# A change to a kernel

A Trainium2 kernel in raw Bass. Each change is traced through the code before it is run; then its result is given, and at the end why.

## The inputs

From the reference program:

~~~python
kernel_name = 'mk_pixart_seq_d2_seqx_r8_2d73e1'
~~~

The reference program's inputs, by name, type and shape:

~~~text
x: float32 [2, 512, 128]
cond_1024: float32 [2, 128]
ctx_1024: float32 [2, 77, 128]
L0_xcond_W_mod: float32 [128, 768]
L0_xcond_b_mod: float32 [768]
L0_xcond_W_qkv: float32 [128, 384]
L0_xcond_b_qkv: float32 [384]
L0_xcond_W_proj: float32 [128, 128]
L0_xcond_b_proj: float32 [128]
L0_xcond_W_qc: float32 [128, 128]
L0_xcond_b_qc: float32 [128]
L0_xcond_W_kvc: float32 [128, 256]
L0_xcond_b_kvc: float32 [256]
L0_xcond_W_cproj: float32 [128, 128]
L0_xcond_b_cproj: float32 [128]
L0_xcond_W_mlp1: float32 [128, 512]
L0_xcond_b_mlp1: float32 [512]
L0_xcond_W_mlp2: float32 [512, 128]
L0_xcond_b_mlp2: float32 [128]
L1_xcond_w_ada: float32 [128, 1152]
L1_xcond_b_ada: float32 [1152]
L1_xcond_w_qkv: float32 [128, 384]
L1_xcond_b_qkv: float32 [384]
L1_xcond_w_so: float32 [128, 128]
L1_xcond_b_so: float32 [128]
L1_xcond_w_q: float32 [128, 128]
L1_xcond_b_q: float32 [128]
L1_xcond_w_kv: float32 [128, 256]
L1_xcond_b_kv: float32 [256]
L1_xcond_w_co: float32 [128, 128]
L1_xcond_b_co: float32 [128]
L1_xcond_w_m1: float32 [128, 1024]
L1_xcond_b_m1: float32 [1024]
L1_xcond_w_m2: float32 [512, 128]
L1_xcond_b_m2: float32 [128]
~~~

## The kernel

This version passes the check below. Parts that the changes do not touch are left out, as marked.

~~~python
from contextlib import ExitStack
import numpy as np
import concourse.bass as bass
from concourse import mybir
ALU = mybir.AluOpType
ACT = mybir.ActivationFunctionType
F32 = mybir.dt.float32
BF16 = mybir.dt.bfloat16
AX_X = mybir.AxisListType.X
B, N, C, S = 2, 512, 128, 77
H, D = 16, 8
P = 128
NT = N // P
SHIFT, WIN = 32, 64
SCALE = float(np.float32(1.0) / np.sqrt(np.float32(D)))
EPS = 1e-6
BIG = 3.0e38
FAR = 1.0e30
ROWS = 9 * D
G = 4
NG = H // G
HH = 8
HEADS = B * H
UNITS = B * NG * NT
# ... lines 25 to 33 stand in the diff
SLOTS, DV = 16, D + 1
MODS = (6, 9)
HID = 512
NC_ = HID // P
VECS = {}
_at = 0
for _name, _n in (("L0_b_mod", 6), ("L0_b_qkv", 3), ("L0_b_proj", 1), ("L0_b_qc", 1), ("L0_b_kvc", 2),
                  ("L0_b_cproj", 1), ("L0_b_mlp1", 4), ("L0_b_mlp2", 1),
                  ("L1_b_ada", 9), ("L1_b_qkv", 3), ("L1_b_so", 1), ("L1_b_q", 1), ("L1_b_kv", 2),
                  ("L1_b_co", 1), ("L1_b_m1", 8), ("L1_b_m2", 1), ("cond", 2)):
    VECS[_name] = _at
    _at += _n
NV = _at
WIDE = ["L0_b_qkv", "L0_b_proj", "L0_b_kvc", "L0_b_cproj", "L0_b_mlp2",
# ... lines 48 to 54 left out
def rooms_in_turns():
    ring = {"M": ["M0", "M1"], "X": ["X0", "X1"], "W": ["W0", "W1"], "Y": ["X0", "X1", "M1"]}
    count, used, turn = {kind: 0 for kind in ring}, {}, {}
    def use(kind, *key):
        if kind in ring:
            room = ring[kind][count[kind] % len(ring[kind])]
            count[kind] += 1
        else:
            room = kind
        turn[key] = (room, used.get(room, 0))
        used[room] = used.get(room, 0) + 1
    use("M", "vecs")
    for n in range(2):
        use("W", "wide", n)
    use("M", "mods", 0)
    for layer in range(2):
        for b in range(B):
            if layer == 0:
                use("M", "lnT", 0, b)
        for b in range(B):
            if layer == 1 and b == 1:
                use("W", "lnT", 3, 1)
            use("M", "qkv", layer, b, "q")
            use("X", "qkv", layer, b, "k")
        if layer == 0:
            use("W", "wide", 2)
        for b in range(B):
            use("W", "qkv", layer, b, "v")
        if layer == 0:
# ... lines 84 to 87 left out
            for t in range(STEPS):
                j = t - LOOK - 1
                for q in range(NT):
                    if t < HEADS:
                        use("Y", "max", t, q)
                    if q < 2 and 0 <= t - LOOK < UNITS:
                        use("W", "sT", 0, t - LOOK, q)
                    if q == 1 and t % G == 0 and 1 <= t // G <= B * NG:
                        use("Y", "mT", 0, t // G - 1)
                    if q == 2 and j % NT == 0 and 0 <= j < UNITS:
                        use("M0", "pv", 0, j // NT)
                if t < 3:
                    use("M0", "gates", t)
                if t == 3:
                    use("M0", "mods", 1)
                if j > 0 and j % NT == 0:
                    use("Y", "pvT", 0, j // NT - 1)
                for at, key in ((T_OUT, ("oT", 0, 0)), (T_OUT + 2, ("out", 0, 0)),
                                (T_OUT + 5, ("lnT", 1, 0)), (T_OUT + 7, ("qc", 0, 0))):
# ... lines 107 to 139 stand in the diff
            if e % 2 == 0 and 1 <= e // 2 <= B * NT:
# ... lines 141 to 148 stand in the diff
                                  (ARRIVE[layer]["qc"], "W" if layer else "M1", ("qc", layer, 1)),
                                  (11, "M1", ("oT", 2 * layer + 1, 0)), (13, "M1", ("out", 3 * layer + 1, 0)),
                                  (15, "M1", ("lnT", 3 * layer + 2, 0))):
                if e == at:
                    use(room, *key)
            if e > HALVES:
                for c in (0, 1) if e == HALVES + 1 else (2, 3):
                    use("X", "mlp", layer, 0, c)
                    if layer == 1:
                        use("W", "mlpb", 0, c)
        use("M", "oT", 2 * layer + 1, 1)
        use("M", "out", 3 * layer + 1, 1)
        use("M", "out", 3 * layer + 2, 0)
        use("M", "lnT", 3 * layer + 2, 1)
        for c in range(NC_):
            use("X", "mlp", layer, 1, c)
            if layer == 1:
                use("W", "mlpb", 1, c)
        if layer == 0:
            use("W", "lnT", 3, 0)
# ... lines 169 to 171 left out
def build(nc, ins, out):
    with ExitStack() as ctx:
# ... lines 174 to 179 left out
        bank = {"X0": 0, "X1": 1, "W0": 2, "W1": 4, "M0": 6, "M1": 7}
# ... lines 181 to 211 left out
        W = {}
        early0 = sb("early0", [P, 2 * HH * S])
        early1 = sb("early1", [P, 2 * HH * S])
        W["wmod0"] = early0[:, 0:6 * C]
        W["wmod1"] = early1[:, 0:9 * C]
        for name, width in (("wqkv0", 3 * C), ("wproj", C), ("wqc0", C), ("wkv0", 2 * C),
# ... lines 218 to 220 left out
            W[name] = sb(name, [P, width])
# ... lines 222 to 226 left out
        for o, (name, chunks, _, gate) in enumerate(OUTS):
            for b in range(B):
                gw[o, b] = sb(f"gw{o}", [P, chunks * C]) if gate and b else W[name]
        ident = sb("ident", [P, P])
        mask16 = sb("mask16", [P, H])
# ... lines 232 to 250 left out
        kblk = sb("kblk", [P, B, H, S])
        vc = sb("vc", [S, 2, B, H, DV])
# ... lines 253 to 261 left out
        QS = [sb(f"QS{b}", [ROWS + 5, H, N], BF16) for b in range(B)]
        KS = [sb(f"KS{b}", [ROWS + 5, H, N], BF16) for b in range(B)]
        V = sb("V", [P, B, NT, H, DV])
        mx = sb("mx", [P, 3, G * NT])
        mxw = sb("mxw", [P, B, H, NT])
# ... lines 267 to 270 left out
        pcT = [big[0:S, :, :].rearrange("p k (h t) -> p k h t", h=H),
               QS[0][:, :, :].rearrange("p h t -> p (h t)").bitcast(F32).rearrange("p (k h t) -> p k h t", k=2, h=H)]
# ... lines 273 to 275 left out
        oT = res[:, :, 1, :]
# ... lines 277 to 284 left out
        scr_q = nc.dram_tensor("scr_q", [2, B, 3 * D, H * N], BF16, kind="Internal").ap()
        scr_k = nc.dram_tensor("scr_k", [2, B, 3, 3, D, H * N], BF16, kind="Internal").ap()
# ... lines 287 to 290 left out
        s_w = {n: sem(f"loaded_{n}") for n in W}
# ... lines 292 to 304 left out
        s_stat = each("ln_stats")
# ... lines 306 to 313 left out
        s_scr = each("scratch_written")
        s_stack = [each(f"stack_loaded{b}_", NG) for b in range(B)]
        s_ms = sem("max_split_steps")
        s_mrow = [sem("max_rows_loaded_a"), sem("max_rows_loaded_b")]
# ... lines 318 to 331 left out
        mT_turn = {("a", n): n for n in range(B * NG)}
        groups = [(b, g) for b in range(B) for g in range(NG)]
# ... lines 334 to 339 left out
        def load_w(eng, name, key):
            src = ins[key]
            dst = W[name][:, :]
# ... lines 343 to 354 left out
        def stack_traffic(sp, layer, b):
            sp.wait_ge(s_parts[b], 2 * layer + 2)
            sp.dma_start(scr_q[layer, b].rearrange("(j d) (h t) -> (d h) j t", j=3, h=H),
                         qp[:, b, :, :]).then_inc(s_scr[b], 16)
            for copy in range(3):
                sp.dma_start(scr_k[layer, b, :, copy].rearrange("i d (h t) -> (d h) i t", h=H),
                             kp[:, b, :, :]).then_inc(s_scr[b], 16)
            sp.wait_ge(s_scr[b], 64 * (layer + 1))
            for g in range(NG):
                w = G * N
                rows = scr_q[layer, b][:, g * w:(g + 1) * w]
                sp.dma_start(QS[b][0:ROWS, G * g:G * (g + 1), :],
                             bass.AP(rows.tensor, rows.offset, [[0, 3]] + [list(a) for a in rows.ap])
                             ).then_inc(s_stack[b][g], 16)
                sp.dma_start(KS[b][0:ROWS, G * g:G * (g + 1), :],
                             scr_k[layer, b].rearrange("i j d n -> (i j d) n")[:, g * w:(g + 1) * w]
                             ).then_inc(s_stack[b][g], 16)
        def max_rows(sp, layer, b, h0, nh, k, slot, sem_, done):
            sp.wait_ge(s_ms, done)
            n = nh * NT
            for j in range(3):
                sp.dma_start(QS[b][ROWS + j:ROWS + j + 1, h0:h0 + nh, :].rearrange("j h (i t) -> j (h i) t", t=P),
                             mparts[0:n, slot, j, :]).then_inc(sem_, 16)
        def pv_done(eng, k):
            n, kt = divmod(k, NT)
            if kt == NT - 1:
                wait_full(eng, "pv", 0, n)
            else:
                eng.wait_ge(s_pvd, n * (NT - 1) + kt + 1)
        def constant_rows(sp):
            sp.wait_ge(s_const, 10)
            for b in range(B):
                for stack, row, first, n in ((KS[b], krow, ROWS, 5), (QS[b], qrow, ROWS + 3, 2)):
                    for r in range(n):
                        sp.dma_start(stack[first + r:first + r + 1, :, :].rearrange("r h (i t) -> r (h i) t", t=P),
                                     row[:, r * P:(r + 1) * P].unsqueeze(1).broadcast_to([1, H * NT, P]))\
                            .then_inc(s_konst, 16)
        @block.sync
        def _(sp):
            load_x(sp, 0)
            load_w(sp, "wmod0", "L0_xcond_W_mod")
            load_x(sp, 1)
            load_w(sp, "wqkv0", "L0_xcond_W_qkv")
            sp.dma_start(ctxt[:, :, :], ins["ctx_1024"].rearrange("b s c -> s b c")).then_inc(s_ctx, 16)
            for name, key in (("wkv0", "W_kvc"), ("wproj", "W_proj"), ("wqc0", "W_qc"), ("wcproj", "W_cproj"),
                              ("wmlp1", "W_mlp1"), ("wmlp2", "W_mlp2")):
                load_w(sp, name, "L0_xcond_" + key)
            for name, key in (("wkv1", "w_kv"), ("wmod1", "w_ada"), ("wqkv1", "w_qkv")):
                load_w(sp, name, "L1_xcond_" + key)
            constant_rows(sp)
            for b in range(B):
                stack_traffic(sp, 0, b)
            for n, (b, g) in enumerate(groups):
                max_rows(sp, 0, b, G * g, G, n, n % 2, s_mrow[n % 2], 3 * (n + 1))
                if n == 0:
                    for name, key in (("wso", "w_so"), ("wqc1", "w_q"), ("wco", "w_co"), ("wm1", "w_m1"),
                                      ("wm2", "w_m2")):
# ... lines 412 to 420 stand in the diff
                             x[:, b, 0:NT - 1, :]).then_inc(s_out, 16)
                sp.dma_start(out[b, SHIFT + (NT - 1) * P:N, :], x[0:P - SHIFT, b, NT - 1, :]).then_inc(s_out, 16)
                sp.dma_start(out[b, 0:SHIFT, :], x[P - SHIFT:P, b, NT - 1, :]).then_inc(s_out, 16)
            sp.wait_ge(s_out, 16 * 3 * B)
        @block.gpsimd
        def _(pool):
            load_vecs(pool, s_vecs1, *(name for name in VECS if name[:2] == "L1"))
            pool.memset(ident[:, :], 0.0).then_inc(s_const, 1)
            pool.memset(mask16[:, :], 1.0).then_inc(s_const, 1)
            pool.wait_ge(s_const, 2)
            pool.affine_select(out=ident[:, :], in_=ident[:, :], compare_op=ALU.not_equal, fill=1.0, base=0,
                               pattern=[[-1, P]], channel_multiplier=1).then_inc(s_ident, 1)
            pool.affine_select(out=mask16[:, :], in_=mask16[:, :], compare_op=ALU.is_ge, fill=0.0, base=0,
                               pattern=[[-D, H]], channel_multiplier=1).then_inc(s_const, 1)
            pool.wait_ge(s_const, 3)
            pool.affine_select(out=mask16[:, :], in_=mask16[:, :], compare_op=ALU.is_ge, fill=0.0, base=D - 1,
                               pattern=[[D, H]], channel_multiplier=-1).then_inc(s_const, 1)
# ... lines 438 to 443 left out
            pool.memset(V[:, :, :, :, D:DV], 1.0).then_inc(s_ones, 1)
# ... lines 445 to 448 left out
            def permute_qk(layer):
                pool.wait_ge(s_w[f"wqkv{layer}"], 16)
                for n in range(2):
                    pool.tensor_copy(wqk[:, layer, n * C:(n + 1) * C].rearrange("p (d h) -> p d h", h=H),
                                     W[f"wqkv{layer}"][:, n * C:(n + 1) * C].rearrange("p (h d) -> p d h", d=D))\
# ... lines 454 to 460 left out
            def gate_outputs():
                for n, (name, chunks, row, gate) in enumerate(OUTS):
                    pool.wait_ge(s_w[name], 16)
                    for b in reversed(range(B)):
                        if gate:
# ... lines 466 to 469 left out
                            for c in range(chunks):
                                pool.tensor_tensor(gw[n, b][:, c * C:(c + 1) * C], W[name][:, c * C:(c + 1) * C],
# ... lines 472 to 486 left out
            def ctx_blocks(layer):
# ... lines 488 to 491 left out
                for b in range(B):
                    pool.tensor_tensor(kblk[:, b, :, :], kcT[:, layer, b, :].unsqueeze(1).broadcast_to([P, H, S]),
                                       mask16[:, :].unsqueeze(2).broadcast_to([P, H, S]), ALU.mult)\
# ... lines 495 to 542 left out
        def _(act):
# ... lines 544 to 546 left out
            def ln_out(n, b):
                ps = read_room(act, "lnT", n, b)
# ... lines 549 to 557 left out
                freed(ins_, "lnT", n, b)
            def k_out(layer, b):
# ... lines 560 to 562 left out
                if layer:
                    act.wait_ge(s_scr[b], 64)
# ... lines 565 to 568 left out
            def exp_sT(layer, u):
                if layer == 0 and u >= 2:
                    pv_done(act, u - 2)
                if layer == 1 and u >= 2:
                    wait_full(act, "pv", 1, u - 2)
                for half in range(2):
                    ps = read_room(act, "sT", layer, u, half)
                    freed(act.activation(pT[:, u % 2, 1024 * half:1024 * (half + 1)], ps, ACT.Exp),
                          "sT", layer, u, half)
            def pv_out(kind, layer, n):
                ps = read_room(act, kind, layer, n)
                if n >= 2:
                    wait_full(act, kind + "T", layer, n - 2)
                freed(act.activation(oraw[:, n % 2, :], ps, ACT.Copy), kind, layer, n)
            def oT_out(m, b):
                ps = read_room(act, "oT", m, b)
                ins_ = act.activation(oT[:, b, :], ps, ACT.Copy)
                freed(ins_, "oT", m, b)
            for layer in range(2):
# ... lines 588 to 611 left out
                        k = min(4, len(GATES) * B - 4 * n)
                        freed(act.activation(gates[:, 4 * n:4 * n + k, :],
                                             ps[:, 0:k * C].rearrange("p (k c) -> p k c", c=C), ACT.Copy), "gates", n)
                if layer == 0:
                    for j in range(UNITS):
                        exp_sT(0, j)
                        if j and j % NT == 0:
                            if j == NT:
                                for b in range(B):
                                    act.wait_ge(s_scr[b], 64)
                            pv_out("pv", 0, j // NT - 1)
                        if j == T_OUT - LOOK:
                            oT_out(0, 0)
                        if j == T_OUT + 5 - LOOK:
# ... lines 626 to 638 stand in the diff
                        wait_read(act, "sc", 0, e)
                        if e >= 2:
                            wait_full(act, "pT", 0, e - 2, 1)
                        act.activation(pr[:, k, :], sc[:, k, :], ACT.Exp).then_inc(s_ex, 1)
                    if layer == 1 and e < HALVES:
                        ps = read_room(act, "sc", 1, e)
                        if e >= 2:
                            act.wait_ge(s_diff, e - 1)
                            act.wait_ge(s_left, e - 1)
# ... lines 648 to 659 stand in the diff
                        if f >= 2:
                            wait_full(act, "pT", 1, f - 2, 1)
                        act.activation(pr[:, k, :], diff[:, k, :], ACT.Exp).then_inc(s_ex, 1)
                        act.wait_ge(s_left, f + 1)
                        if f >= 2:
                            act.wait_ge(s_pr, f - 1)
                        act.activation(taken[:, k, :], left[:, k, :], ACT.Exp, scale=-1.0, bias=negbig[:, 0:1])\
                            .then_inc(s_ex, 1)
                    f = e - 1 - layer
                    if 0 <= f < HALVES:
                        s = f // 2
                        if s >= 2 and f % 2 == 0:
                            wait_full(act, "pvc", layer, s - 2)
                        for part in range(2):
# ... lines 674 to 679 left out
                    if f >= 0 and f % 2 == 0 and f // 2 < B * NT:
                        pv_out("pvc", layer, f // 2)
                    if e == ARRIVE[layer]["oT"] + 1:
                        oT_out(2 * layer, 1)
                    if e == ARRIVE[layer]["lnT"] + 1:
# ... lines 685 to 705 left out
        def _(dve):
            state = {"rden": 0, "ms": 0}
            def ln_stats(n, b):
                if n:
                    wait_read(dve, "out", n - 1, b)
                    dve.wait_ge(s_hat[b], n)
                else:
                    dve.wait_ge(s_x[b], 48)
                for i in range(NT):
                    last = dve.bn_stats(stats[:, b, i, :], x[:, b, i, :])
                last.then_inc(s_stat[b], 1)
                dve.wait_ge(s_stat[b], n + 1)
                for i in range(NT):
                    last = dve.bn_aggr(mv[:, b, i, :], stats[:, b, i, :])
                last.then_inc(s_mv[b], 1)
                dve.wait_ge(s_mv[b], n + 1)
                dve.tensor_scalar(vareps[:, b, :], mv[:, b, :, 1], EPS, None, ALU.add).then_inc(s_ve[b], 1)
            def ln_norm(n, b):
                dve.wait_ge(s_rstd[b], n + 1)
                for i in range(NT):
                    last = dve.tensor_scalar(xhat[:, b, i, :], x[:, b, i, :], mv[:, b, i, 0:1], rstd[:, b, i:i + 1],
                                             ALU.subtract, ALU.mult)
                last.then_inc(s_hat[b], 1)
            def q_out(layer, b):
# ... lines 730 to 732 left out
                if layer:
                    dve.wait_ge(s_scr[b], 64)
# ... lines 735 to 743 left out
            def v_out(layer, b):
# ... lines 745 to 748 left out
                for i in range(NT):
                    ins_ = dve.tensor_tensor(V[:, b, i, :, 0:D],
                                             ps[:, i * C:(i + 1) * C].rearrange("p (h d) -> p h d", h=H),
                                             wide[:, BV[layer], :].rearrange("p (h d) -> p h d", d=D), ALU.add)
                freed(ins_, "qkv", layer, b, "v")
            def split_max(n, rows, key):
                k = state["ms"]
                slot = n % 2
                ps = read_room(dve, *key)[0:rows, 0:P]
                if n >= 2:
                    dve.wait_ge(s_mrow[slot], 48 * (n // 2))
                dve.tensor_scalar(mparts[0:rows, slot, 0, :], ps, -1.0, None, ALU.mult).then_inc(s_ms, 1)
                dve.wait_ge(s_ms, k + 1)
                ins_ = dve.scalar_tensor_tensor(out=mres[0:rows, :], in0=ps, scalar=-1.0,
                                                in1=mparts[0:rows, slot, 0, :], op0=ALU.mult, op1=ALU.subtract)
                freed(ins_, *key)
                wait_read(dve, *key)
                dve.tensor_copy(mparts[0:rows, slot, 1, :], mres[0:rows, :]).then_inc(s_ms, 1)
                dve.wait_ge(s_ms, k + 2)
                dve.tensor_tensor(mparts[0:rows, slot, 2, :], mres[0:rows, :], mparts[0:rows, slot, 1, :],
                                  ALU.subtract).then_inc(s_ms, 1)
                state["ms"] = k + 3
# ... lines 771 to 781 left out
            def residual(n, b):
                ps = read_room(dve, "out", n, b)
                dve.wait_ge(s_xb[b], n + 1)
                ins_ = dve.tensor_tensor(x[:, b, :, :], ps.rearrange("p (i c) -> p i c", c=C), x[:, b, :, :], ALU.add)
                freed(ins_, "out", n, b)
# ... lines 787 to 798 left out
            for b in range(B):
                ln_stats(0, b)
# ... lines 801 to 810 left out
            dve.tensor_copy(vecs_dh[:, :].rearrange("r (d h) -> r d h", h=H),
                            vecs[:, :].rearrange("r (h d) -> r d h", d=D)).then_inc(s_dh, 1)
            for b in range(B):
                ln_norm(0, b)
# ... lines 815 to 823 left out
            def qc_out(layer, b):
                c = VECS["L0_b_qc" if layer == 0 else "L1_b_q"]
                ps = read_room(dve, "qc", layer, b)
                freed(dve.tensor_scalar(qf[:, b, :], ps, cols[:, c:c + 1], SCALE, ALU.add, ALU.mult), "qc", layer, b)
            def reduce_window(b, i, half):
                ps = read_room(dve, "maxw", b, i, half)
                freed(dve.tensor_reduce(mxw[:, b, HH * half:HH * (half + 1), i],
                                        ps.rearrange("p (h k) -> p h k", k=WIN), AX_X, ALU.max), "maxw", b, i, half)
            def divide_window(u):
                b, i = steps[u]
                divide(("pvT", 1, u), o_view(b, i, 1, 0, H), 1, H)
# ... lines 835 to 840 left out
            for layer in range(2):
                if layer:
                    residual(2, 1)
                    ln_stats(3, 1)
                q_out(layer, 0)
                if layer:
                    ln_norm(3, 1)
# ... lines 848 to 863 left out
                if layer == 0:
                    for t in range(STEPS):
                        n, hh = divmod(t, G)
                        if t < HEADS and hh == 0 and n >= 3:
                            wait_full(dve, "mT", 0, n - 3)
                        for q in range(NT):
# ... lines 870 to 873 left out
                            if q == 1 and hh == 0 and 1 <= n <= B * NG:
                                split_max(n - 1, G * NT, ("mT", 0, n - 1))
                        if t == 3:
                            mod_out(1)
                        j = t - LOOK - 1
                        if j > 0 and j % NT == 0:
                            b, g = groups[j // NT - 1]
                            divide(("pvT", 0, j // NT - 1), o_view(b, 0, NT, G * g, G), NT, G)
                        if t == T_OUT + 2:
                            residual(0, 0)
                            ln_stats(1, 0)
                        if t == T_OUT + 3:
                            ln_norm(1, 0)
                        if t == T_OUT + 7:
                            qc_out(0, 0)
                else:
                    for half in range(2):
# ... lines 891 to 906 stand in the diff
                    if layer == 0 and e < HALVES:
                        ps = read_room(dve, "sc", 0, e)
                        pv3 = ps.rearrange("p (a n) -> p a n", a=2)[:, :, 0:HH * S // 2]\
                            .rearrange("p a (h s) -> p a h s", s=S)
                        dve.tensor_reduce(cmax[:, k, :].rearrange("p (a h) -> p a h", a=2), pv3, AX_X, ALU.max)\
                            .then_inc(s_cmax, 1)
                        dve.wait_ge(s_cmax, e + 1)
                        if e >= 2:
                            dve.wait_ge(s_ex, e - 1)
                        freed(dve.tensor_tensor(
                            sc[:, k, :].rearrange("p (a h s) -> p a h s", a=2, s=S), pv3,
                            cmax[:, k, :].rearrange("p (a h) -> p a h", a=2).unsqueeze(3)
                            .broadcast_to([P, 2, HH // 2, S]), ALU.subtract), "sc", 0, e)
# ... lines 920 to 928 left out
                        for h in range(HH):
                            dve.wait_ge(s_top, base + h + 1)
                            dve.match_replace(out=row(left, h), in_to_replace=top[:, k, h, 0:8],
                                              in_values=row(sc, h), imm_value=-BIG).then_inc(s_top, 1)
                        for h in range(HH):
                            dve.wait_ge(s_top, base + HH + h + 1)
                            dve.max(top[:, k, h, 8:16], row(left, h)).then_inc(s_top, 1)
                        for h in range(HH):
                            dve.wait_ge(s_top, base + 2 * HH + h + 1)
                            ins_ = dve.match_replace(out=row(left, h), in_to_replace=top[:, k, h, 8:16],
                                                     in_values=row(left, h), imm_value=-BIG)
                        ins_.then_inc(s_left, 1)
                    if e >= 5 and e % 2:
# ... lines 942 to 950 stand in the diff
                    if e == ARRIVE[layer]["out"] + 1:
                        ln_norm(3 * layer + 1, 1)
                    if e == ARRIVE[layer]["qc"]:
                        qc_out(layer, 1)
                    if e == 14:
                        residual(3 * layer + 1, 0)
                        ln_stats(3 * layer + 2, 0)
                    if e == 15:
                        ln_norm(3 * layer + 2, 0)
                if layer == 1:
                    for c in range(NC_):
                        gate_mul(0, c)
                residual(3 * layer + 1, 1)
                ln_stats(3 * layer + 2, 1)
                ln_norm(3 * layer + 2, 1)
                residual(3 * layer + 2, 0)
                if layer == 0:
                    ln_stats(3, 0)
                    ln_norm(3, 0)
                else:
                    for c in range(NC_):
                        gate_mul(1, c)
                    residual(5, 1)
        @block.tensor
        def _(pe):
            def ln_T(n, b):
                ps = open_room(pe, "lnT", n, b)
                pe.wait_ge(s_hat[b], n + 1)
                for i in range(NT):
                    last = pe.transpose(ps[:, i * P:(i + 1) * P], xhat[:, b, i, :], ident[:, :])
                filled(last, "lnT", n, b)
            def qk(layer, b):
# ... lines 983 to 985 left out
                wait_read(pe, "lnT", 3 * layer, b)
                for n, part in enumerate("qk"):
# ... lines 988 to 990 left out
            def v(layer, b):
                w = W[f"wqkv{layer}"]
# ... lines 993 to 997 left out
            def o_turn(m, b, *last_pv):
                ps = open_room(pe, "oT", m, b)
                wait_read(pe, *last_pv)
                for i in range(NT):
                    last = pe.transpose(ps[:, i * P:(i + 1) * P], o[:, b, i, :], ident[:, :])
                filled(last, "oT", m, b)
            def project(n, m, b):
                ps = open_room(pe, "out", n, b)
                wait_read(pe, "oT", m, b)
                pe.wait_ge(s_gw[n], B * ((1 if OUTS[n][3] else 0) + 1))
                if not OUTS[n][3]:
                    pe.wait_ge(s_w[OUTS[n][0]], 16)
                for i in range(NT):
                    last = pe.matmul(ps[:, i * C:(i + 1) * C], oT[:, b, i * P:(i + 1) * P], gw[n, b][:, :],
                                     start=True, stop=True)
                filled(last, "out", n, b)
# ... lines 1014 to 1036 left out
            def mod_columns(layer):
                ps = open_room(pe, "mods", layer)
                pe.wait_ge(s_w[f"wmod{layer}"], 16)
                for k in range(MODS[layer]):
                    last = pe.matmul(ps[:, B * k:B * (k + 1)], W[f"wmod{layer}"][:, k * C:(k + 1) * C],
                                     silu_c[:, :], start=True, stop=True)
                filled(last, "mods", layer)
            def gate_rows(n):
                ps = open_room(pe, "gates", n)
                for k in range(4 * n, min(4 * n + 4, len(GATES) * B)):
# ... lines 1047 to 1050 left out
                    pe.matmul(dst, silu_c[:, b:b + 1].broadcast_to([P, P]),
                              W[f"wmod{gl}"][:, gi * C:(gi + 1) * C], start=True, stop=False)
# ... lines 1053 to 1059 left out
            def max_L0(j, q):
                b, h = divmod(j, H)
# ... lines 1062 to 1066 left out
            def sT_L0(j, half):
                n, kt = divmod(j, NT)
                b, g = groups[n]
                if kt == 0 and half == 0:
                    pe.wait_ge(s_konst, 16 * 7 * B)
                    pe.wait_ge(s_mrow[n % 2], 48 * (n // 2 + 1))
                ps = open_room(pe, "sT", 0, j, half)
                for t in range(2):
                    h = G * g + 2 * half + t
                    last = pe.matmul(ps[:, t * N:(t + 1) * N], KS[b][0:ROWS + 3, h, kt * P:(kt + 1) * P],
                                     QS[b][0:ROWS + 3, h, :], start=True, stop=True)
                filled(last, "sT", 0, j, half)
            def pv_L0(j):
                n, kt = divmod(j, NT)
                b, g = groups[n]
                ps = open_room(pe, "pv", 0, n) if kt == 0 else room("pv", 0, n)
                if g == 0 and kt == 0:
                    wait_read(pe, "qkv", 0, b, "v")
                for half in range(2):
                    wait_read(pe, "sT", 0, j, half)
                for hh in range(G):
                    last = pe.matmul(ps[QUAD * hh:QUAD * hh + DV, :], V[:, b, kt, G * g + hh, :],
                                     pT[:, j % 2, hh * N:(hh + 1) * N], start=(kt == 0), stop=(kt == NT - 1))
                if kt == NT - 1:
                    filled(last, "pv", 0, n)
                else:
                    last.then_inc(s_pvd, 1)
            def pv_turn(kind, layer, n):
                ps = open_room(pe, kind + "T", layer, n)
# ... lines 1096 to 1098 left out
                filled(last, kind + "T", layer, n)
            def mx_turn(key, src, rows, *last_max):
                ps = open_room(pe, *key)
                wait_read(pe, *last_max)
                filled(pe.transpose(ps[0:rows, 0:P], src, ident[:, :]), *key)
            def cross_scores(layer, e):
                b, i = steps[e // 2]
                if e % (2 * NT) == 0:
                    wait_read(pe, "qc", layer, b)
# ... lines 1108 to 1123 left out
            def cross_pv(layer, s):
# ... lines 1125 to 1128 left out
                for h in range(H):
                    if h % 4 == 0:
                        wait_read(pe, "pT", layer, 2 * s + h // HH, h // 4 % 2)
                    q, c = h % G * QUAD, h // G
                    last = pe.matmul(ps[q:q + DV, c * P:(c + 1) * P], vc[:, layer, b, h, :], pcT[layer][:, s % 2, h, :],
                                     start=True, stop=True)
                filled(last, "pvc", layer, s)
            def max_L1(b, i, half):
                if i == 0:
                    for g in range(2 * half, 2 * half + 2):
                        pe.wait_ge(s_stack[b][g], 64)
                ps = open_room(pe, "maxw", b, i, half)
                for hb in range(HH):
                    h = HH * half + hb
                    for w in range(2):
                        t0 = i * P + w * WIN
                        last = pe.matmul(ps[w * WIN:(w + 1) * WIN, hb * WIN:(hb + 1) * WIN],
# ... lines 1146 to 1152 stand in the diff
                    if i == 0:
                        pe.wait_ge(s_mrow[n % 2], 48 * (n // 2 + 1))
                    for half in range(2):
                        ps = open_room(pe, "sT", 1, u, half)
                        for hb in range(HH):
                            h = HH * half + hb
                            last = pe.matmul(ps[:, hb * P:(hb + 1) * P], KS[b][:, h, t0:t0 + P],
                                             QS[b][:, h, t0:t0 + P], start=True, stop=True)
                        filled(last, "sT", 1, u, half)
                elif stage == "V":
                    ps = open_room(pe, "pv", 1, u)
                    if i == 0:
                        wait_read(pe, "qkv", 1, b, "v")
                    for half in range(2):
                        wait_read(pe, "sT", 1, u, half)
                    for h in range(H):
                        q, c = h % G * QUAD, h // G
                        last = pe.matmul(ps[q:q + DV, c * P:(c + 1) * P], V[:, b, i, h, :],
                                         pT[:, u % 2, h * P:(h + 1) * P], start=True, stop=True)
                    filled(last, "pv", 1, u)
                else:
                    pv_turn("pv", 1, u)
            def qc(layer, b):
                ps = open_room(pe, "qc", layer, b)
                pe.wait_ge(s_w[f"wqc{layer}"], 16)
                wait_read(pe, "lnT", 3 * layer + 1, b)
                filled(pe.matmul(ps, W[f"wqc{layer}"][:, :], hT[:, b, :], start=True, stop=True), "qc", layer, b)
            def mlp_in(layer, b, c):
                name = "wmlp1" if layer == 0 else "wm1"
                w = W[name]
                pe.wait_ge(s_w[name], 16)
                wait_read(pe, "lnT", 3 * layer + 2, b)
# ... lines 1185 to 1191 left out
            for layer in range(2):
                if layer == 0:
                    for b in range(B):
                        ln_T(0, b)
                for b in range(B):
                    if layer == 1 and b == 1:
                        ln_T(3, 1)
# ... lines 1199 to 1203 left out
                if layer == 0:
                    ps = open_room(pe, "ctxT")
                    pe.wait_ge(s_chat, B)
                    for l2, src in enumerate((chat, ctxt)):
# ... lines 1208 to 1211 left out
                    for l2 in range(2):
                        w = W[f"wkv{l2}"]
# ... lines 1214 to 1221 left out
                    for t in range(STEPS):
                        j = t - LOOK - 1
                        for q in range(NT):
# ... lines 1225 to 1228 left out
                            if q == 1 and t % G == 0 and 1 <= t // G <= B * NG:
                                n = t // G - 1
                                mx_turn(("mT", 0, n), mx[:, n % 3, :], G * NT, "max", t - 1, NT - 1)
                            if q == 2 and 0 <= j < UNITS:
                                pv_L0(j)
                        if t < 3:
                            gate_rows(t)
                        if t == 3:
                            mod_columns(1)
                        if j > 0 and j % NT == 0:
                            pv_turn("pv", 0, j // NT - 1)
                        if t == T_OUT:
                            o_turn(0, 0, "pvT", 0, NG - 1)
                        if t == T_OUT + 2:
                            project(0, 0, 0)
                        if t == T_OUT + 5:
                            ln_T(1, 0)
# ... lines 1246 to 1280 stand in the diff
                        project(3 * layer, 2 * layer, 1)
                    if e == ARRIVE[layer]["lnT"]:
                        ln_T(3 * layer + 1, 1)
                    if e == ARRIVE[layer]["qc"]:
                        qc(layer, 1)
                    if e == 11:
                        o_turn(2 * layer + 1, 0, "pvcT", layer, NT - 1)
                    if e == 13:
                        project(3 * layer + 1, 2 * layer + 1, 0)
                    if e == 15:
                        ln_T(3 * layer + 2, 0)
                    if e > HALVES:
                        for c in (0, 1) if e == HALVES + 1 else (2, 3):
                            mlp_in(layer, 0, c)
                o_turn(2 * layer + 1, 1, "pvcT", layer, B * NT - 1)
                project(3 * layer + 1, 2 * layer + 1, 1)
                mlp_out(3 * layer + 2, 0)
                ln_T(3 * layer + 2, 1)
                for c in range(NC_):
                    mlp_in(layer, 1, c)
                if layer == 0:
                    ln_T(3, 0)
# ... lines 1303 to 1325 left out
~~~

## The check

Each version is built for the chip and then run in the instruction-level simulator with its race detector on. The run must end, and the outputs must be finite and agree with the reference within bounds. A version can fail by a data race, a semaphore race, a deadlock, NaN or inf, wrong values, a read of memory that it has not written, or a refusal by the build. The simulator fills memory that was never written with NaN and refuses most reads of bytes that still belong to an earlier tile. The race detector takes semaphore waits and drains, with what follows from them, as order. Queue order serves between TensorE's matmuls and transposes, except in the row-tile case below; on another engine it does not order a compute instruction's write after an earlier compute instruction's read, whatever the distance. It also counts as data races, when nothing orders them, two engines on one PSUM bank and 32-partition quadrant, reads included; two matmuls from different row tiles of one tiling mode into one bank and quadrant; and two Pool instructions in which different Q7 cores both read or both write the same 16 partitions, the cores being counted from each operand's start partition. A wait on an engine's compute instruction covers its earlier compute instructions. Most reads of SBUF or PSUM bytes last written under another tensor's name are refused, padding included.

## Change 1, to the kernel above

~~~diff
--- before.py
+++ after.py
@@ -25,9 +25,8 @@
 LOOK = G + 3
 STEPS = HEADS + LOOK + 2
 T_OUT = UNITS // B + LOOK + 2
-WINDOWS_0 = [(stage, u - lag) for u in range(NT + 2) for lag, stage in enumerate("SVT") if 0 <= u - lag < NT]
-WINDOWS_1 = {-1: [("S", 4)], 0: [("V", 4), ("S", 5), ("V", 5), ("T", 4), ("S", 6)],
-             1: [("V", 6), ("T", 5), ("S", 7)], 2: [("V", 7), ("T", 6)]}
+WINDOWS = "S0 S1 V0 max S2 V1 T0 S3 V2 T1 S4 V3 T2 T3 oT V4 S5 out T4 V5 lnT T5 S6 qc".split()
+WINDOWS_LATE = {0: ("V6", "S7"), 1: ("V7", "T6"), 2: ("T7",)}
 ARRIVE = ({"oT": -1, "out": 1, "lnT": 3, "qc": 5}, {"oT": 2, "out": 3, "lnT": 4, "qc": 5})
 HALVES = B * NT * 2
 QUAD = 32
@@ -107,33 +106,32 @@
                     if t == at:
                         use("Y", *key)
         else:
-            def window(stage, u):
-                if stage == "S":
+            def window(item):
+                u = int(item[1]) if item[1:].isdigit() else None
+                if item == "max":
+                    for half in range(2):
+                        for i in range(NT):
+                            use("X", "maxw", 1, i, half)
+                    use("M1", "mT", 1, 1)
+                elif u is None:
+                    use("X", *{"oT": ("oT", 2, 0), "out": ("out", 3, 0), "lnT": ("lnT", 4, 0), "qc": ("qc", 1, 0)}[item])
+                elif item[0] == "S":
                     for half in range(2):
                         use("W", "sT", 1, u, half)
                 else:
-                    use(*(("M0", "pv") if stage == "V" else ("M1", "pvT")), 1, u)
+                    use(*(("M0", "pv") if item[0] == "V" else ("M1", "pvT")), 1, u)
             for half in range(2):
                 for i in range(NT):
                     use("X", "maxw", 0, i, half)
             use("M1", "mT", 1, 0)
-            for stage, u in WINDOWS_0:
-                window(stage, u)
-            for n in range(2 * NT):
-                use("X", "maxw", 1, n % NT, n // NT)
-                if n == 1:
-                    use("W", "oT", 2, 0)
-                if n == 3:
-                    use("W", "out", 3, 0)
-            use("M1", "mT", 1, 1)
-            use("W", "lnT", 4, 0)
-            use("W", "qc", 1, 0)
+            for item in WINDOWS:
+                window(item)
         for e in range(-1, HALVES + 3):
             if e + 1 < HALVES:
                 use("W", "sc", layer, e + 1)
             if layer == 1:
-                for stage, u in WINDOWS_1.get(e, ()):
-                    window(stage, u)
+                for item in WINDOWS_LATE.get(e, ()):
+                    window(item)
             if 1 <= e <= HALVES:
                 for part in range(2):
                     use("X", "pT", layer, e - 1, part)
@@ -141,8 +139,6 @@
                 use("M0", "pvc", layer, e // 2 - 1)
             if e % 2 == 0 and e >= 4:
                 use("M1", "pvcT", layer, e // 2 - 2)
-            if layer == 1 and e == 2:
-                window("T", B * NT - 1)
             for at, room, key in ((ARRIVE[layer]["oT"], "M1", ("oT", 2 * layer, 1)),
                                   (ARRIVE[layer]["out"], "M1", ("out", 3 * layer, 1)),
                                   (ARRIVE[layer]["lnT"], "W" if layer else "M1", ("lnT", 3 * layer + 1, 1)),
@@ -412,9 +408,7 @@
                         load_w(sp, name, "L1_xcond_" + key)
             for b in range(B):
                 stack_traffic(sp, 1, b)
-            for b in range(B):
-                n = B * NG + b
-                max_rows(sp, 1, b, 0, H, n, n % 2, s_mrow[n % 2], 3 * (n + 1))
+            max_rows(sp, 1, 1, 0, H, B * NG + 1, 1, s_mrow[1], 3 * (B * NG + 2))
             for b in range(B):
                 wait_read(sp, "out", 5, b)
                 sp.dma_start(out[b, SHIFT:SHIFT + (NT - 1) * P, :].rearrange("(i p) c -> p i c", p=P),
@@ -626,13 +620,20 @@
                             ln_out(1, 0)
                     pv_out("pv", 0, B * NG - 1)
                 else:
-                    for u in range(NT):
+                    max_rows(act, 1, 0, 0, H, B * NG, 0, s_mrow[0], 3 * (B * NG + 1))
+                    for u in range(NT + 1):
                         exp_sT(1, u)
+                        if u == 1:
+                            for b in range(B):
+                                act.wait_ge(s_scr[b], 128)
                         if u:
                             pv_out("pv", 1, u - 1)
-                    pv_out("pv", 1, NT - 1)
                     oT_out(2, 0)
+                    pv_out("pv", 1, 4)
+                    exp_sT(1, 5)
+                    pv_out("pv", 1, 5)
                     ln_out(4, 0)
+                    exp_sT(1, 6)
                 for e in range(HALVES + 4):
                     k = e % 2
                     if layer == 0 and e < HALVES:
@@ -648,12 +649,11 @@
                         freed(act.activation(sc[:, k, :].rearrange("p (a n) -> p a n", a=2),
                                              ps.rearrange("p (a n) -> p a n", a=2)[:, :, 0:HH * S // 2], ACT.Copy),
                               "sc", 1, e)
-                        for stage, u in ((("exp", 4), ("pv", 4)), (("exp", 5), ("pv", 5), ("exp", 6)),
-                                         (("pv", 6), ("exp", 7)), (("pv", 7),))[e] if e < NT else ():
-                            if stage == "exp":
-                                exp_sT(1, u)
-                            else:
-                                pv_out("pv", 1, u)
+                        if e == 0:
+                            pv_out("pv", 1, 6)
+                            exp_sT(1, 7)
+                        if e == 1:
+                            pv_out("pv", 1, 7)
                     if layer == 1 and 1 <= e <= HALVES:
                         f, k = e - 1, (e - 1) % 2
                         act.wait_ge(s_diff, f + 1)
@@ -891,16 +891,17 @@
                         for i in range(NT):
                             reduce_window(0, i, half)
                     split_max(B * NG, H * NT, ("mT", 1, 0))
+                    for half in range(2):
+                        for i in range(NT):
+                            reduce_window(1, i, half)
+                    split_max(B * NG + 1, H * NT, ("mT", 1, 1))
                     for u in range(NT):
                         divide_window(u)
-                    for n in range(2 * NT):
-                        reduce_window(1, n % NT, n // NT)
-                        if n == 3:
-                            residual(3, 0)
-                            ln_stats(4, 0)
-                        if n == 5:
-                            ln_norm(4, 0)
-                    split_max(B * NG + 1, H * NT, ("mT", 1, 1))
+                    residual(3, 0)
+                    ln_stats(4, 0)
+                    divide_window(4)
+                    ln_norm(4, 0)
+                    divide_window(5)
                     qc_out(1, 0)
                 for e in range(HALVES + 4):
                     k = e % 2
@@ -942,9 +943,8 @@
                         s = (e - 5) // 2
                         b, i = steps[s]
                         divide(("pvcT", layer, s), o_view(b, i, 1, 0, H), 1, H)
-                    if layer == 1:
-                        for u in ((), (4, 5), (6, 7))[e] if e < 3 else ():
-                            divide_window(u)
+                    if layer == 1 and e in (1, 2):
+                        divide_window(5 + e)
                     if e == ARRIVE[layer]["out"]:
                         residual(3 * layer, 1)
                         ln_stats(3 * layer + 1, 1)
@@ -1146,7 +1146,23 @@
                                          QS[b][0:ROWS, h, t0:t0 + WIN], KS[b][0:ROWS, h, t0:t0 + WIN],
                                          start=True, stop=True)
                 filled(last, "maxw", b, i, half)
-            def window(stage, u):
+            def window_maxima(b):
+                for half in range(2):
+                    for i in range(NT):
+                        max_L1(b, i, half)
+                mx_turn(("mT", 1, b), mxw[:, b, :, :].rearrange("p h i -> p (h i)"), H * NT, "maxw", b, NT - 1, 1)
+            def window(item):
+                if item == "max":
+                    return window_maxima(1)
+                if item == "oT":
+                    return o_turn(2, 0, "pvT", 1, NT - 1)
+                if item == "out":
+                    return project(3, 2, 0)
+                if item == "lnT":
+                    return ln_T(4, 0)
+                if item == "qc":
+                    return qc(1, 0)
+                stage, u = item[0], int(item[1])
                 b, i = steps[u]
                 if stage == "S":
                     n, t0 = B * NG + b, i * P
@@ -1246,35 +1262,21 @@
                         if t == T_OUT + 7:
                             qc(0, 0)
                 else:
-                    for half in range(2):
-                        for i in range(NT):
-                            max_L1(0, i, half)
-                    mx_turn(("mT", 1, 0), mxw[:, 0, :, :].rearrange("p h i -> p (h i)"), H * NT, "maxw", 0, NT - 1, 1)
-                    for stage, u in WINDOWS_0:
-                        window(stage, u)
-                    for n in range(2 * NT):
-                        max_L1(1, n % NT, n // NT)
-                        if n == 1:
-                            o_turn(2, 0, "pvT", 1, NT - 1)
-                        if n == 3:
-                            project(3, 2, 0)
-                    mx_turn(("mT", 1, 1), mxw[:, 1, :, :].rearrange("p h i -> p (h i)"), H * NT, "maxw", 1, NT - 1, 1)
-                    ln_T(4, 0)
-                    qc(1, 0)
+                    window_maxima(0)
+                    for item in WINDOWS:
+                        window(item)
                 for e in range(-1, HALVES + 3):
                     if e + 1 < HALVES:
                         cross_scores(layer, e + 1)
                     if layer == 1:
-                        for stage, u in WINDOWS_1.get(e, ()):
-                            window(stage, u)
+                        for item in WINDOWS_LATE.get(e, ()):
+                            window(item)
                     if 1 <= e <= HALVES:
                         cross_turn(layer, e - 1)
                     if e % 2 == 0 and 1 <= e // 2 <= B * NT:
                         cross_pv(layer, e // 2 - 1)
                     if e % 2 == 0 and e >= 4:
                         pv_turn("pvc", layer, e // 2 - 2)
-                    if layer == 1 and e == 2:
-                        window("T", B * NT - 1)
                     if e == ARRIVE[layer]["oT"]:
                         o_turn(2 * layer, 1, "pvT", layer, B * (NG if layer == 0 else NT) - 1)
                     if e == ARRIVE[layer]["out"]:
~~~

### Trace

1. The diff, in order.
- Tables: `WINDOWS_0`/`WINDOWS_1` become `WINDOWS` and `WINDOWS_LATE = {0: ("V6", "S7"), 1: ("V7", "T6"), 2: ("T7",)}`.
- `rooms_in_turns`: batch 1 maxima move in after V0. `oT`, `out`, `lnT`, `qc` of batch 0 move from ring W to ring X. The late windows follow `sc` in each trip.
- Sync queue: only the layer 1 batch 1 `max_rows` stays, with `s_mrow[1]` and threshold 3*10 = 30.
- ScalarE before the loop: issues `max_rows` for batch 0 with `s_mrow[0]` and threshold 27, runs exp 0 to 4 with pv 0 to 3, then `oT`, pv4, exp5, pv5, `ln_out`, exp6.
- ScalarE in the loop: e == 0 runs pv6 and exp7, e == 1 runs pv7.
- VectorE: `split_max(9)` comes before the divides. Divides 4 and 5 come before the loop, 6 and 7 at e = 1, 2.
- TensorE: `window_maxima` and `window(item)` follow the tables.

2. `max_rows(act, 1, 0, 0, H, B * NG, 0, s_mrow[0], 3 * (B * NG + 1))`. With B*NG = 8, n = 8 and the threshold is 27, which is what nine calls of `split_max` give. S0 waits for `48 * (8 // 2 + 1)` = 240 on `s_mrow[0]`; n = 0, 2, 4, 6 gave 192, and three DMAs of 16 give 48 more. Do increments from two queues mix? The 192 was waited for by TensorE at n = 6 and by `split_max(8)` before s_ms reaches 27, so the new ones come after. A DMA from the ACT queue is a legal HWDGE issue according to the Trainium skill's page "DMA: Bandwidth & Descriptors", and source and destination dtypes are those of the SP version. This closes.

3. The removed block on the sync queue. Waits for both batches' scratch used to precede the DMA for n = 8, so everything behind S0 followed them. The new ScalarE code has `act.wait_ge(s_scr[b], 128)` for both batches at u == 1, before the first layer 1 `pv_out`. 64 per layer gives 128 after layer 1. exp0 and exp1 write `pT` before that wait; whether `pT` shares bytes with `qp` or `kp` is in lines left out. It stays open on the printed lines.

4. `split_max(9)` directly after the batch 1 reductions: slot 1 waits for `s_mrow[1]` at 48*4 = 192, reached by n = 7. `mres` is rewritten only after the wait on s_ms 28, which also covers the earlier VectorE reads. This is in order.

5. Queue by queue up to V3, can the engines pass one another? S0 takes W0 and W1, S1 takes them again after exp0. V0 waits for exp0. The maxima go to X0 and X1, read by VectorE reductions. S2 waits for exp1, which has no pv wait. V1 needs M0, freed by `pv_out` 0 behind exp1. T0 needs M1, freed by `split_max(9)`. S3 needs exp2, which needs V0. V2 needs pv1, behind exp2. T1 needs divide 0. S4 needs exp3, and `s_mrow[1]` at 240 from the sync queue. V3 needs pv2, behind exp3. No cycle so far.

6. T2 needs divide 1. T3 needs pv3, which is behind exp4 on ScalarE; S4 was issued earlier. `oT` waits for divide 3. V4 needs pv3 read and exp4. S5 needs exp4. `out` needs `oT_out(2, 0)`, directly behind pv3. T4 needs pv4, behind `oT_out`. V5 needs exp5, and exp5 needs S5 and V3. `lnT` needs `ln_norm(4, 0)`, behind divide 4, which needs T4. T5 needs pv5 and divide 4. S6 needs exp5. `qc` needs `ln_out(4, 0)`, behind pv5 and ahead of exp6. All of these were issued earlier on their queues, so the prefix runs out.

7. Now the loop on TensorE. At e = -1, `cross_scores(layer, 0)` opens a W room; call it A, free once the matching half of exp6 is read. At e = 0, `cross_scores(layer, 1)` comes first and opens the other room, B. Then `WINDOWS_LATE[0]` runs V6 and S7. V6 needs exp6 and pv5 read, both ahead of the ScalarE loop. S7 opens two W rooms: half 0 takes A, half 1 takes B. The room table gives the same turns: `use("W", "sc", layer, e + 1)` precedes `window(item)`, and the ring is `["W0", "W1"]`.

8. Who empties B? Its tenant is `sc` 1 of layer 1. The reader is ScalarE, `ps = read_room(act, "sc", 1, e)` with e = 1, freed by the Copy into `sc[:, k, :]`. Nothing in the visible code reads `("sc", 1, 1)` earlier.

9. The ScalarE queue at e = 0: read and free `sc` 0, then `if e == 0: pv_out("pv", 1, 6)` and `exp_sT(1, 7)`. pv6 waits for V6, which is issued. `exp_sT(1, 7)` waits for pv 5, satisfied, then reads half 0, which S7 can fill because A is free. For half 1 it waits until S7 half 1 is full.

10. Does that close a ring? S7 half 1 waits until room B is read, which is the e = 1 Copy of `sc` 1. That Copy stands behind exp7 half 1 on the same in-order ScalarE stream. exp7 half 1 waits for S7 half 1. The cycle is complete. The old table avoided it: S5 and S6 at TensorE e = 0 were met by `("exp", 5)` and `("exp", 6)` at ScalarE e = 1, after `sc` 1 was read; S7 at e = 1 was met by exp7 at e = 2, after `sc` 2. The new code pairs S7 at trip 0 with exp7 at trip 0, one too early.

11. Could `open_room` let S7 through? Its body is in the lines left out. The turn numbers of `rooms_in_turns` exist for waiting on the former tenant's reader, and the passing kernel reuses W0 and W1 hundreds of times with no other guard in sight. Without that wait those reuses would already be races.

12. The rest, briefly: divides 6 and 7 at e = 1 and 2 match T6 and T7 at e = 1 and 2, and `pv_out` 7 matches V7 at e = 1. They lie behind the stall.

13. Weighing: the `pT` question of step 3 is only a possibility on unseen layout. The ring of step 10 depends on no timing: TensorE stops at S7 half 1 and ScalarE at exp7 half 1 on every schedule, and the other engines dry up behind them. The forecast is a deadlock.

Verdict before the run: it deadlocks (chance of passing: 4 in 100).

### Result

The version deadlocked.

~~~text
DeadlockException: Deadlock detected!
simulate(): machine quiescent with 44 timeline(s) still parked — deadlock:
  core 0 I-183: parked on SemWait { wait: SyncWait { sync_type: semaphore, id: 110, ant_name: Some("free_M0"), wait_mode: sem_ge_imm, wait_value: Some(47), wait_reg: None }, receive_overhead_ns: 0 }
  core 0 I-2127: parked on SemWait { wait: SyncWait { sync_type: semaphore, id: 108, ant_name: Some("free_W0"), wait_mode: sem_ge_imm, wait_value: Some(53), wait_reg: None }, receive_overhead_ns: 7 }
  core 0 I-368: parked on SemWait { wait: SyncWait { sync_type: semaphore, id: 189, ant_name: Some("cross_exp"), wait_mode: sem_ge_imm, wait_value: Some(18), wait_reg: None }, receive_overhead_ns: 35 }
[cut]
~~~

## Trying a fix

Step 10 found this ring. The `free_W0` wait for 53 is likely held by unread `sc` 1; `exp_sT(1, 7)` at `e == 0` bars that read. The `free_M0` 47 and `cross_exp` 18 waits likely follow from it; the rest is cut.

~~~diff
--- before.py
+++ after.py
@@ -652,6 +652,6 @@
                         if e == 0:
                             pv_out("pv", 1, 6)
+                        if e == 1:
                             exp_sT(1, 7)
-                        if e == 1:
                             pv_out("pv", 1, 7)
                     if layer == 1 and 1 <= e <= HALVES:
~~~

ScalarE now copies `sc` 1 before `exp_sT(1, 7)`, so S7 half 1 gets its room. At TensorE trip 1, `sc` 2 needs exp7 half 0, V7 needs exp7 and pv6, and T6 needs pv6; divide 6 and T7 follow. The room table still matches TensorE, and T7 precedes the first `pvc`, which guards `oraw`. The remaining risk is a race over shared buffers in left-out lines, hidden so far by the stall; it seems modest. Chance of passing: 84 in 100.

The patched version passed the check.

The run confirms that the cycle is gone and that the left-out buffer layout raised no objection in the simulator; the patched version was not run on a chip. The patch cures the fault: the Copy of `sc` 1 now precedes `exp_sT(1, 7)`. It gives up only issuing exp7 in ScalarE's trip 0; S7 stays in TensorE's trip 0. That the `free_M0` and `cross_exp` waits follow from the ring stays an inference.

## Why change 1 failed

A room opens only after its former tenant was read, and each stream takes its waits in program order. `open_room` is left out; the deadlock bears the rule out. Before the change, `sc` 1 was read ahead of `("exp", 5)` and `sc` 2 ahead of `("exp", 7)`. A chip would likely hang too, since the Trainium skill's page "Debugging Trainium Hangs" names unsatisfiable semaphore waits as a cause; not run there.

The trace in hindsight. Steps 7 to 10 decided it, and the cause is the real one. By the printed turns room B is W0 and room A is W1. S7 half 1 is the 54th tenant of W0 there, so it must wait for 53 reads.

Step 11 is false in "hundreds of times": the printed table gives 135 turns on W0 and W1 together in the passing kernel, and 131 after the change. Its inference that `open_room` waits for the former reader rested on left-out lines; the deadlock confirms it.

Step 3 left open whether `pT` shares bytes with `qp` or `kp`. The patched version keeps those lines and was accepted, so the simulator has no objection there; the layout stays unseen. The orders of steps 2 and 4 also stand in the patched version.

To carry over. When a step that fills or reads a reused room is moved, list each room's tenants in order and check that the read which frees the room does not stand behind a wait for the room's next tenant, on the same stream or through other streams; here `sc` 1 had to be read before ScalarE waited for S7 half 1 in `exp_sT(1, 7)`.
